# A change to a kernel

A Trainium2 kernel in raw Bass. Each change is traced through the code before it is run; then its result is given, and at the end why.

## The inputs

From the reference program:

~~~python
kernel_name = 'mk_flamingo_gated_d2_seqx_r4_58bd3a'
~~~

The reference program's inputs, by name, type and shape:

~~~text
x: float32 [8, 100, 512]
ctx_2048: float32 [8, 361, 512]
g_xattn: float32 [2]
g_ffn: float32 [2]
L0_xattn_wq: float32 [512, 2048]
L0_xattn_wk: float32 [512, 512]
L0_xattn_wv: float32 [512, 512]
L0_xattn_wo: float32 [2048, 512]
L0_xattn_wk_ctx: float32 [512, 512]
L0_xattn_wv_ctx: float32 [512, 512]
L0_xattn_q_norm_w: float32 [128]
L0_xattn_k_norm_w: float32 [128]
L0_ffn_w_fc: float32 [1280, 512]
L0_ffn_w_proj: float32 [512, 1280]
L1_xattn_Wq: float32 [512, 512]
L1_xattn_bq: float32 [512]
L1_xattn_Wkv: float32 [512, 1024]
L1_xattn_bkv: float32 [1024]
L1_xattn_Wp: float32 [512, 512]
L1_xattn_bp: float32 [512]
L1_ffn_gate_w: float32 [16, 512]
L1_ffn_w1: float32 [16, 512, 352]
L1_ffn_w2: float32 [16, 352, 512]
L1_ffn_sw1: float32 [1, 512, 352]
L1_ffn_sw2: float32 [1, 352, 512]
~~~

## The kernel

This version passes the check below. Parts that the changes do not touch are left out, as marked.

~~~python
from contextlib import ExitStack
import concourse.bass as bass
from concourse import mybir
F32 = mybir.dt.float32
BF16 = mybir.dt.bfloat16
ALU = mybir.AluOpType
ACT = mybir.ActivationFunctionType
AX = mybir.AxisListType.X
NB, T, D = 8, 100, 512
SC = 361
KC = D // 128
CROWS = (128, 128, 105)
NC = len(CROWS)
COFF = (0, 128, 256)
HQ, HKV, HD = 16, 4, 128
# ... lines 16 to 21 left out
FH = 1280
FC = FH // 128
HALF = NB // 2
H1, D1 = 16, 32
# ... lines 26 to 37 left out
def layer0_attention(nc, env, x, ctxT, wq, wk, wv, wo, wkc, wvc, qw, kw, cos, sin, gates):
    X, ident, gate = env["X"], env["ident"], env["gate"]
    with ExitStack() as ctx:
        def sb(name, shape, dt=F32):
            return ctx.enter_context(nc.sbuf_tensor("a_" + name, shape, dt))
        def ps(name, shape, dt=F32):
            return ctx.enter_context(nc.psum_tensor("a_" + name, shape, dt))
        def sem(name):
            return ctx.enter_context(nc.semaphore("a_" + name))
        wq_sb = sb("wq", [128, KC, HQ * HD])
# ... lines 48 to 51 left out
        xn, xnT = sb("xn", [T, D]), sb("xnT", [128, KC, T])
# ... lines 53 to 70 left out
        identb, mask = sb("identb", [T, T], BF16), sb("mask", [T, T], BF16)
        mx, nm = sb("mx", [T, HQ]), sb("nm", [T, HQ])
        den, rden = sb("den", [T, HQ]), sb("rden", [T, HQ])
# ... lines 74 to 78 left out
        pT = [ps(f"pT{i}", [128, 512]) for i in range(2)]
# ... lines 80 to 93 left out
        s_full, nm_ready = sem("s_full"), sem("nm_ready")
# ... lines 95 to 105 left out
        def _(sp):
            sp.dma_start(X[0:T], x.rearrange("b p d -> p b d")).then_inc(x_in, 16)
# ... lines 108 to 128 left out
        def _(pe):
            def piece(u, j, first=False):
# ... lines 131 to 149 left out
                if j <= KS or j == VS:
                    pe.wait_ge(piece_dve, DVEP * u + XT + 1)
                    n, lhs = T, [xnT[:, c, :] for c in range(KC)]
                else:
                    k = j - (K0 if j < VS else V0)
                    pe.wait_ge(ctx_in, 16 * (u + 1))
                    n, lhs = CROWS[k], [ctx_sb[:, c, COFF[k]:COFF[k] + CROWS[k]] for c in range(KC)]
# ... lines 157 to 186 left out
            def scores(b, h):
# ... lines 188 to 191 left out
                nc.tensor.matmul(pS[h % 2][0:T, SC:KEYS0], identb[:], mask[:], start=False, stop=True)\
                    .then_inc(s_full, 1)
# ... lines 194 to 210 left out
            def project_out(b, g):
                pe.wait_ge(av_done, 1 + HKV * b + g + 1)
                if g == 0:
                    pe.wait_ge(wo_in, 16)
                    pe.wait_ge(y_done, b + 1)
                for h in range(REP * g, REP * g + REP):
                    mm = nc.tensor.matmul(pY[0:T, :], aT[:, h, :], wo_sb[:, h, :], start=(h == 0), stop=(h == HQ - 1))
                if g == HKV - 1:
                    mm.then_inc(y_full, 1)
# ... lines 220 to 232 left out
            pe.sem_inc(pv_full, 2)
# ... lines 234 to 241 left out
        def _(act):
# ... lines 243 to 249 left out
            def batch(b, more):
                for g in range(HKV):
                    act.wait_ge(turn_full, TURNS * b + g + 1)
                    nc.scalar.copy(qT[:, REP * g:REP * (g + 1), :],
                                   pT[g % 2][:, 0:REP * T].rearrange("p (r t) -> p r t", r=REP)).then_inc(turn_free, 1)
                act.wait_ge(piece_dve, DVEP * b + DVEP)
                nc.scalar.activation(qsr[:], qss[:], ACT.Sqrt, bias=eps_rms[0:T, :])
                nc.scalar.activation(ksr[:], kss[:], ACT.Sqrt, bias=eps_rms[:, :]).then_inc(sqrt_done, 1)
                for j in range(VS, VS + 4):
# ... lines 259 to 261 left out
                    nc.scalar.copy(v_sb[0:n, c, :], pR[j % 2][0:n, :]).then_inc(piece_act, 1)
                for g in range(HKV):
                    act.wait_ge(turn_full, TURNS * b + 4 + g + 1)
                    nc.scalar.copy(kT[:, g, :], pT[g % 2][:, 0:KEYS0]).then_inc(turn_free, 1)
                for i in range(HQ + 2):
                    if i < HQ:
                        act.wait_ge(nm_ready, HQ * b + i + 1)
                        nc.scalar.activation(P[:, i % 3, :], pS[i % 2][0:T, 0:KEYS0], ACT.Exp, bias=nm[:, i:i + 1],
                                             scale=qscale[:, i:i + 1], accum_out=den[:, i:i + 1]).then_inc(exp_done, 1)
                    if more and SLOT.get(i, XT) != XT:
                        squares(b + 1, SLOT[i])
                    if i >= 2:
# ... lines 274 to 277 left out
                        nc.scalar.copy(PTs[:, h // REP % 2, :, h % REP * T:(h % REP + 1) * T],
                                       pT[h % 2][:, 0:4 * T].rearrange("p (c t) -> p c t", c=4)).then_inc(turn_free, 1)
            act.sem_inc(turn_free, 2)
            act.sem_inc(exp_done, 2)
# ... lines 282 to 284 left out
            nc.scalar.activation(std[:], mv[:, :, 1:2], ACT.Sqrt, bias=eps_ln[0:T, :]).then_inc(std_ready, 1)
# ... lines 286 to 291 left out
        def _(dve):
# ... lines 293 to 295 left out
            def rotate(dst, j, c_ap, s_ap):
# ... lines 297 to 305 left out
                nc.vector.tensor_tensor(dst, t1[:], t2[:], ALU.add).then_inc(piece_dve, 1)
# ... lines 307 to 329 left out
            def batch(b, more):
# ... lines 331 to 346 left out
                for i in range(HQ + 5):
                    if i < HQ:
                        dve.wait_ge(s_full, HQ * b + i + 1)
# ... lines 350 to 372 left out
                nc.vector.scalar_tensor_tensor(X[0:T, b, :], pY[0:T, :], gate[0:T, 0:1], X[0:T, b, :],
                                               ALU.mult, ALU.add).then_inc(y_done, 1)
            dve.sem_inc(av_done, 1)
            dve.sem_inc(y_done, 1)
# ... lines 377 to 383 left out
            dve.sem_inc(gate_ready, 1)
# ... lines 385 to 395 left out
            dve.sem_inc(var_ready, 1)
# ... lines 397 to 406 left out
def layer0_ffn(nc, env, w_fcT, w_projT):
    X, ident, gate = env["X"], env["ident"], env["gate"]
    N = HALF * T
    with ExitStack() as ctx:
        def sb(name, shape, dt=F32):
            return ctx.enter_context(nc.sbuf_tensor("b_" + name, shape, dt))
        def ps(name, shape, dt=F32):
            return ctx.enter_context(nc.psum_tensor("b_" + name, shape, dt))
        def sem(name):
            return ctx.enter_context(nc.semaphore("b_" + name))
        wf, wp = sb("wf", [128, KC * FH]), sb("wp", [128, FC * D])
# ... lines 418 to 421 left out
        mean, thr, nthr, scale = sb("mean", [128, 2]), sb("thr", [128, 2]), sb("nthr", [128, 2]), sb("scale", [128, 1])
# ... lines 423 to 435 left out
        q_ready = sem("q_ready")
# ... lines 437 to 451 left out
        def _(pe):
# ... lines 453 to 463 left out
            pe.wait_ge(q_ready, 1)
            pe.wait_ge(xlo_ready, NB)
            with pe.Fori(0, 2) as f:
# ... lines 467 to 475 left out
                pe.wait_ge(q_ready, 2)
# ... lines 477 to 487 left out
        def _(act):
            act.sem_inc(relu_ready, 2)
            act.wait_ge(var_ready, 1)
            nc.scalar.activation(std[:], mv[:, :, 1:2], ACT.Sqrt, bias=eps[:]).then_inc(std_ready, 1)
# ... lines 492 to 509 left out
            with act.Fori(0, 2) as f:
                for m in range(FC + 2):
# ... lines 512 to 515 left out
                    if 1 <= m <= FC:
                        act.wait_ge(sq_ready, 2 + FC * f + m)
                        nc.scalar.copy(hp[:, 0, m - 1, :], hid[:, (m - 1) % 2, :]).then_inc(hi_ready, 1)
                    if m >= 2:
                        act.wait_ge(rest_ready, 2 + FC * f + m - 1)
                        nc.scalar.copy(hp[:, 1, m - 2, :], rest[:, (m - 2) % 2, :]).then_inc(mid_ready, 1)
        @block.vector
        def _(dve):
            dve.sem_inc(o_done, 2)
# ... lines 525 to 531 left out
            dve.sem_inc(var_ready, 1)
# ... lines 533 to 569 left out
            for i, (w, q) in enumerate(((wf, qf), (wp, qp))):
# ... lines 571 to 573 left out
                nc.vector.scalar_tensor_tensor(q[:].rearrange("p c n -> p (c n)"), w[:], thr[:, i:i + 1], below[:],
                                               ALU.is_gt, ALU.subtract).then_inc(q_ready, 1)
                dve.drain()
            dve.sem_inc(sq_ready, 2)
            dve.sem_inc(rest_ready, 2)
            dve.sem_inc(lo_ready, 2)
            with dve.Fori(0, 2) as f:
# ... lines 581 to 597 left out
                for j in range(HALF):
                    dve.wait_ge(o_full, HALF * f + j + 1)
                    nc.vector.scalar_tensor_tensor(X[0:T, HALF * f + j, :], pO[j % 2][0:T, :], scale[0:T, :],
                                                   X[0:T, HALF * f + j, :], ALU.mult, ALU.add).then_inc(o_done, 1)
# ... lines 602 to 609 left out
def layer1_context(nc, env, ctxT, Wkv, bkv):
    X, mv, rstd = env["X"], env["mv"], env["rstd"]
    K3T, V, vstep = env["K3T"], env["V"], env["vstep"]
    NCH = NB * NC
    with ExitStack() as ctx:
        def sb(name, shape, dt=F32):
            return ctx.enter_context(nc.sbuf_tensor("c_" + name, shape, dt))
        def ps(name, shape, dt=F32):
            return ctx.enter_context(nc.psum_tensor("c_" + name, shape, dt))
        def sem(name):
            return ctx.enter_context(nc.semaphore("c_" + name))
# ... lines 621 to 624 left out
        Vf = sb("Vf", [128, NCH, D])
        bias = sb("bias", [128, 2 * D])
        kb, kq, rest = sb("kb", [128, D]), sb("kq", [128, D]), sb("rest", [128, D])
        absv = sb("absv", [128, D])
        amax, step, inv = sb("amax", [128, H1]), sb("step", [128, H1]), sb("inv", [128, H1])
        k3 = sb("k3", [128, 2, H1, 3 * D1], BF16)
        vmax, vall, vinv = sb("vmax", [128, D]), sb("vall", [128, D]), sb("vinv", [128, D])
        stats, std, eps = sb("stats", [T, 6]), sb("std", [T, NB, 1]), sb("eps", [T, 1])
        identb = env["identb"]
        pK = [ps(f"pK{i}", [128, 512]) for i in range(2)]
        pV = [ps(f"pV{i}", [128, 512]) for i in range(2)]
        pT = [[ps(f"pT{i}{j}", [128, 512]) for j in range(2)] for i in range(2)]
# ... lines 637 to 650 left out
        def _(sp):
# ... lines 652 to 654 left out
            sp.dma_start(bias[:], bkv.partition_broadcast(128)).then_inc(bias_in, 16)
            with sp.Fori(1, NB // 2) as w:
# ... lines 657 to 660 left out
        def _(pool):
            nc.gpsimd.memset(identb[:], 0.0)
            pool.drain()
            nc.gpsimd.affine_select(out=identb[:], in_=identb[:], compare_op=ALU.not_equal, fill=1.0, base=0,
# ... lines 665 to 668 left out
        def _(pe):
            def turn(w, k):
# ... lines 671 to 673 left out
                for j in range(2):
                    out = pT[k % 2][j][:].bitcast(BF16)
                    for r in range(8):
                        mm = nc.tensor.transpose(out[0:96, r * 128:r * 128 + n], k3[0:n, k % 2, 8 * j + r, :],
                                                 identb[0:n, 0:n])
                mm.then_inc(turned, 1)
            pe.sem_inc(turned, 2)
            pe.wait_ge(w_in, 16)
            pe.wait_ge(ident_ready, 1)
            with pe.Fori(0, NB // 2) as w:
                for k in range(BODY):
# ... lines 685 to 689 left out
                    for half, out in ((0, pK[k % 2]), (1, pV[k % 2])):
                        for d in range(KC):
                            mm = nc.tensor.matmul(out[0:n, :], ctx_sb[i][:, d, COFF[c]:COFF[c] + n],
                                                  wkv[:, d, half * D:(half + 1) * D], start=(d == 0), stop=(d == KC - 1))
# ... lines 694 to 698 left out
        def _(act):
            act.sem_inc(copied, 4)
            act.wait_ge(var_ready, 1)
            nc.scalar.activation(std[:], mv[:, :, 1:2], ACT.Sqrt, bias=eps[:]).then_inc(std_ready, 1)
            with act.Fori(0, NB // 2) as w:
                for k in range(BODY + 1):
                    if k < BODY:
# ... lines 706 to 708 left out
                        nc.scalar.copy(k3[0:n, k % 2, :, 0:D1], kq[0:n, :].rearrange("p (h d) -> p h d", d=D1))\
# ... lines 710 to 714 left out
                        nc.scalar.copy(k3[0:n, k % 2, :, D1:2 * D1], rest[0:n, :].rearrange("p (h d) -> p h d", d=D1))\
                            .then_inc(mid_ready, 1)
                    if k >= 1:
# ... lines 718 to 721 left out
                        for j in range(2):
                            nc.scalar.copy(K3T[:, 8 * j:8 * j + 8, bass.ds(at, n)],
                                           pT[q % 2][j][:].bitcast(BF16).rearrange("p (r t) -> p r t", t=128)[0:96, :, 0:n])\
                                .then_inc(copied, 1)
        @block.vector
        def _(dve):
            dve.sem_inc(kv_read, 2)
            dve.sem_inc(lo_ready, 1)
# ... lines 730 to 733 left out
            for b in range(NB):
                nc.vector.bn_stats(stats[:], X[0:T, b, :])
# ... lines 736 to 738 left out
            dve.sem_inc(var_ready, 1)
            dve.wait_ge(std_ready, 1)
            nc.vector.reciprocal(rstd[:], std[:])
            with dve.Fori(0, NB // 2) as w:
                for k in range(BODY):
                    i, c = k // NC, k % NC
                    n = CROWS[c]
                    heads = lambda t: t[0:n, :].rearrange("p (h d) -> p h d", d=D1)
                    wide = lambda t: t[0:n, :].unsqueeze(2).to_broadcast([n, H1, D1])
                    dve.wait_ge(kv_full, BODY * w + k + 1)
                    nc.vector.tensor_tensor(kb[0:n, :], pK[k % 2][0:n, :], bias[0:n, 0:D], ALU.add)
                    dve.drain()
                    nc.vector.tensor_reduce(amax[0:n, :], heads(kb), AX, ALU.max, apply_absolute_value=True)
                    dve.drain()
                    fake_quant_steps(nc, dve, amax[0:n, :], step[0:n, :], inv[0:n, :])
                    nc.vector.tensor_tensor(heads(kb), heads(kb), wide(inv), ALU.mult)
                    dve.drain()
                    nc.vector.tensor_scalar(kb[0:n, :], kb[0:n, :], MAGIC, -MAGIC, ALU.add, ALU.add)
                    dve.drain()
                    nc.vector.tensor_tensor(heads(kq), heads(kb), wide(step), ALU.mult).then_inc(kq_ready, 1)
                    ch = 2 * NC * w + NC * i + c
                    nc.vector.tensor_tensor(Vf[0:n, ch, :], pV[k % 2][0:n, :], bias[0:n, D:2 * D], ALU.add)\
                        .then_inc(kv_read, 1)
                    dve.drain()
                    dve.wait_ge(hi_ready, BODY * w + k + 1)
                    nc.vector.tensor_tensor(heads(rest), heads(kq), k3[0:n, k % 2, :, 0:D1], ALU.subtract)\
                        .then_inc(rest_ready, 1)
                    dve.wait_ge(abs_ready, BODY * w + k + 1)
                    nc.vector.tensor_tensor(vmax[0:n, :], absv[0:n, :], vmax[0:n, :], ALU.max)
                    dve.drain()
                    dve.wait_ge(mid_ready, BODY * w + k + 1)
                    nc.vector.tensor_tensor(k3[0:n, k % 2, :, 2 * D1:3 * D1], heads(rest), k3[0:n, k % 2, :, D1:2 * D1],
                                            ALU.subtract).then_inc(lo_ready, 1)
            dve.drain()
            dve.sem_inc(vmax_ready, 1)
            dve.wait_ge(vall_ready, 1)
            fake_quant_steps(nc, dve, vall[:], vstep[:], vinv[:])
            with dve.Fori(0, NB) as b:
                for c in range(NC):
                    n = CROWS[c]
                    v = Vf[0:n, NC * b + c, :]
                    nc.vector.tensor_tensor(v, v, vinv[0:n, :], ALU.mult)
                    dve.drain()
                    nc.vector.tensor_scalar(V[0:n, NC * b + c, :], v, MAGIC, -MAGIC, ALU.add, ALU.add)
def layer1_attention(nc, env, Wq, bq, Wp, bp):
    X, gate, ident, identb, mv, rstd = (env[k] for k in ("X", "gate", "ident", "identb", "mv", "rstd"))
    K3T, V, vstep = env["K3T"], env["V"], env["vstep"]
    PARTS = 3
    PW = -(-KEYS1 // PARTS)
    PIECE = [(s * PW, min(KEYS1, (s + 1) * PW) - s * PW) for s in range(PARTS)]
# ... lines 789 to 794 stand in the diff
        def ps(name, shape, dt=F32):
            return ctx.enter_context(nc.psum_tensor("d_" + name, shape, dt))
        def sem(name):
            return ctx.enter_context(nc.semaphore("d_" + name))
        wq, wp = sb("wq", [128, KC, D]), sb("wp", [128, KC, D])
        bq_sb, bp_sb = sb("bq", [T, D]), sb("bp", [T, D])
        xn, xnT = sb("xn", [T, D]), sb("xnT", [128, KC, T])
        qb = sb("qb", [T, D])
        amax, qinv = sb("amax", [T, H1]), sb("qinv", [T, H1])
# ... lines 804 to 821 stand in the diff
        rounded = sem("rounded")
        t_full = [sem("t0_full"), sem("t1_full")]
        t_free = [sem("t0_free"), sem("t1_free")]
# ... lines 825 to 851 stand in the diff
            return bank
        @block.sync
        def _(sp):
            sp.dma_start(wq[:], Wq.rearrange("(c p) n -> p c n", p=128)).then_inc(w_in, 16)
            sp.dma_start(bq_sb[:], bq.partition_broadcast(T)).then_inc(bias_in, 16)
            sp.dma_start(bp_sb[:], bp.partition_broadcast(T)).then_inc(bias_in, 16)
            sp.dma_start(wp[:], Wp.rearrange("(c p) n -> p c n", p=128)).then_inc(w_in, 16)
        @block.tensor
        def _(pe):
            def take(at, base, name):
                bank, k = at[name]
                pe.wait_ge(t_free[bank], base + k + 1)
                return bank
            def turn_x(at, base, t):
                bank = take(at, base, "x")
                pe.wait_ge(xn_ready, t + 1)
# ... lines 868 to 891 stand in the diff
                    n = min(512, keys - a)
                    mm = nc.tensor.matmul(pS[s][0:T, a:a + n], Q3T[:, h, :], K3T[:, h, key + a:key + a + n],
                                          start=True, stop=True)
                mm.then_inc(s_full[s], 1)
            def turn_probs(at, base, t, h, g):
                if g == 0:
                    pe.wait_ge(rounded, 2 + H1 * t + h + 1)
                bank = take(at, base, ("t", h, g))
                out = pT[bank][:].bitcast(BF16)
                for r in range(G):
                    ch = G * g + r
                    key = SC * (ch // NC) + COFF[ch % NC]
                    mm = nc.tensor.transpose(out[:, r * T:(r + 1) * T], I[:, h % 2, key:key + 128], identb[0:T, 0:T])
                mm.then_inc(t_full[bank], 1)
            def values(at, base, t, h):
                bank, k = at[("t", h, 2)]
                pe.wait_ge(t_free[bank], 1 + base + k + 1)
                bank = take(at, base, ("v", h))
                for ch in range(NCH):
                    n = CROWS[ch % NC]
                    mm = nc.tensor.matmul(pT[bank][0:T, 0:D1], IT[0:n, h % 2, ch, :], V[0:n, ch, h * D1:(h + 1) * D1],
                                          start=(ch == 0), stop=(ch == NCH - 1))
                mm.then_inc(t_full[bank], 1)
            def slot(at, base, t, h, new=None):
                for g in range(PARTS):
                    if new:
# ... lines 918 to 958 stand in the diff
                bank = full(act, at, base, "x")
# ... lines 960 to 981 stand in the diff
            def copy_probs(at, base, t, h):
                for g in range(3):
# ... lines 984 to 1035 stand in the diff
                fake_quant_steps(nc, dve, amax[:], qnew[:], qinv[:], SCALE)
                nc.vector.tensor_tensor(heads(qb), heads(qb), qinv[:].unsqueeze(2).to_broadcast([T, H1, D1]), ALU.mult)
                dve.drain()
# ... lines 1039 to 1044 stand in the diff
            def maxima(t, h):
                first = PARTS * (h % 2)
                for s, (_, keys) in enumerate(PIECE):
                    dve.wait_ge(s_full[s], H1 * t + h + 1)
# ... lines 1049 to 1056 stand in the diff
                nc.vector.tensor_scalar(I[:, h % 2, 0:KEYS1], E[:, h % 2, :], MAGIC, -MAGIC, ALU.add, ALU.add)\
                    .then_inc(rounded, 1)
            def finish(t):
                nc.vector.tensor_reduce(rden[:], dsum[:], AX, ALU.add)
# ... lines 1061 to 1095 stand in the diff
                nc.vector.memset(I[:, i, KEYS1:KEYS1 + PAD], 0.0)
            dve.wait_ge(bias_in, 32)
# ... lines 1098 to 1112 stand in the diff
    GR, GS = 4, 4
    with ExitStack() as ctx:
        def sb(name, shape, dt=F32):
            return ctx.enter_context(nc.sbuf_tensor("e_" + name, shape, dt))
        def ps(name, shape, dt=F32):
            return ctx.enter_context(nc.psum_tensor("e_" + name, shape, dt))
        def sem(name):
            return ctx.enter_context(nc.semaphore("e_" + name))
        NW = 2
        w1_sb = [sb(f"w1{i}", [128, KC, EH]) for i in range(NW)]
        w2_sb = [sb(f"w2{i}", [128, len(EROWS), D]) for i in range(NW)]
        gw = sb("gw", [128, KC, NE])
        xn = sb("xn", [T, 2, D])
        xT = sb("xT", [128, KC, NB * T])
        hT = sb("hT", [128, 2, len(EROWS), N])
        stats, mv, eps = sb("stats", [T, 6]), sb("mv", [T, NB, 2]), sb("eps", [T, 1])
        std, rstd = sb("std", [T, NB, 1]), sb("rstd", [T, NB, 1])
        score = sb("score", [T, NB, NE])
        pair = sb("pair", [T, NB * GR, 6])
        gscore = sb("gscore", [T, NB, GR])
        grank, gcmp = sb("grank", [T, NB, GR]), sb("gcmp", [T, NB, GR])
        rank, cmp = sb("rank", [T, NB, NE]), sb("cmp", [T, NB, NE])
        total = sb("total", [T, NB, 1])
        weight = sb("weight", [T, NB, NE + 1])
        pH = [ps(f"pH{i}", [128, 512]) for i in range(3)]
        pO = [ps(f"pO{i}", [128, 512]) for i in range(4)]
# ... lines 1139 to 1152 left out
        def number(e, i):
            return e if isinstance(e, int) else NW * e + i
        @block.sync
        def _(sp):
# ... lines 1157 to 1163 left out
            with sp.Fori(1, NE // NW) as w:
# ... lines 1165 to 1170 left out
        def _(pe):
            pe.sem_inc(o_full, OPER)
            for b in range(NB):
# ... lines 1174 to 1176 left out
                for c in range(KC):
                    mm = nc.tensor.transpose(pX[b % 2][:, c * T:(c + 1) * T], xn[:, b % 2, c * 128:(c + 1) * 128],
                                             ident[0:T, 0:T])
# ... lines 1180 to 1187 left out
            def hidden_half(e, i, half):
                if half == 0:
                    pe.wait_ge(w_in[i], 48 * (e // NW + 1) if isinstance(e, int) else 48 * (e + 1))
# ... lines 1191 to 1212 left out
            with pe.Fori(0, NE // NW) as w:
# ... lines 1214 to 1217 left out
        def _(act):
            act.sem_inc(h_ready, 3)
            act.wait_ge(var_ready, 1)
            nc.scalar.activation(std[:], mv[:, :, 1:2], ACT.Sqrt, bias=eps[:]).then_inc(std_ready, 1)
            for b in range(NB):
                act.wait_ge(x_full, b + 1)
                nc.scalar.copy(xT[:, :, b * T:(b + 1) * T], pX[b % 2][:, 0:KC * T].rearrange("p (c t) -> p c t", c=KC))\
# ... lines 1225 to 1237 left out
            with act.Fori(0, NE // NW) as w:
# ... lines 1239 to 1242 left out
        def _(dve):
# ... lines 1244 to 1246 left out
            for b in range(NB):
                nc.vector.bn_stats(stats[:], X[0:T, b, :])
# ... lines 1249 to 1251 left out
            dve.sem_inc(var_ready, 1)
# ... lines 1253 to 1255 left out
            for b in range(NB):
                if b >= 2:
                    dve.wait_ge(x_full, b - 1)
                nc.vector.tensor_scalar(xn[:, b % 2, :], X[0:T, b, :], mv[:, b, 0:1], rstd[:, b, :],
# ... lines 1260 to 1262 left out
            op(nc.vector.tensor_tensor(pair[:, :, 0:3], s4[:, :, 0:3], s4[:, :, 1:4], ALU.add))
            op(nc.vector.tensor_tensor(pair[:, :, 3:5], s4[:, :, 0:2], s4[:, :, 2:4], ALU.add))
            op(nc.vector.tensor_tensor(pair[:, :, 5:6], s4[:, :, 0:1], s4[:, :, 3:4], ALU.add))
            op(nc.vector.tensor_reduce(gscore[:].rearrange("p b g -> p (b g)"), pair[:], AX, ALU.max))
            def rank_of(rank_, cmp_, v, n):
                op(nc.vector.memset(rank_[:], 0.0))
                for j in range(n):
                    if j + 1 < n:
                        nc.vector.tensor_tensor(cmp_[:, :, j + 1:n], v[:, :, j:j + 1].to_broadcast([T, NB, n - j - 1]),
                                                v[:, :, j + 1:n], ALU.is_ge)
                    if j:
                        nc.vector.tensor_tensor(cmp_[:, :, 0:j], v[:, :, j:j + 1].to_broadcast([T, NB, j]),
                                                v[:, :, 0:j], ALU.is_gt)
                    op(nc.vector.memset(cmp_[:, :, j:j + 1], 0.0))
                    op(nc.vector.tensor_tensor(rank_[:], rank_[:], cmp_[:], ALU.add))
            rank_of(grank, gcmp, gscore, GR)
            op(nc.vector.tensor_scalar(grank[:], grank[:], 2.0, None, ALU.is_lt))
            op(nc.vector.tensor_tensor(s4, s4, grank[:].rearrange("p b g -> p (b g)").unsqueeze(2)
                                       .to_broadcast([T, NB * GR, GS]), ALU.mult))
# ... lines 1282 to 1284 left out
            op(nc.vector.tensor_reduce(total[:], score[:], AX, ALU.add))
            op(nc.vector.tensor_scalar(total[:], total[:], 1e-20, None, ALU.add))
            op(nc.vector.reciprocal(total[:], total[:]))
            op(nc.vector.memset(weight[:], 1.0))
            op(nc.vector.tensor_tensor(weight[:, :, 0:NE], score[:], total[:].to_broadcast([T, NB, NE]), ALU.mult))
            op(nc.vector.tensor_scalar(weight[:], weight[:], gate[0:T, 3:4], None, ALU.mult))
            dve.sem_inc(o_done, 4)
            def expert(e, i):
                at = number(e, i)
                for k in range(NB):
                    dve.wait_ge(o_full, OPER + OPER * at + k + 1)
                    nc.vector.scalar_tensor_tensor(X[0:T, k, :], pO[k % 4][0:T, :], weight[:, k, bass.ds(at, 1)],
                                                   X[0:T, k, :], ALU.mult, ALU.add).then_inc(o_done, 1)
                dve.drain()
                dve.sem_inc(w_used[i], 1)
            with dve.Fori(0, NE // NW) as w:
# ... lines 1301 to 1303 left out
def build(nc, dram, out, stop="E"):
    with ExitStack() as ctx:
        X = ctx.enter_context(nc.sbuf_tensor("X", [128, NB, D], F32))
        ident = ctx.enter_context(nc.sbuf_tensor("ident", [128, 128], F32))
        gate = ctx.enter_context(nc.sbuf_tensor("gate", [128, 4], F32))
        env = {"X": X, "ident": ident, "gate": gate}
        layer0_attention(nc, env, dram["x"], dram["ctxT"], dram["wq"], dram["wk"], dram["wv"], dram["wo"],
# ... lines 1311 to 1313 left out
        with ExitStack() as inner:
            def sb(name, shape, dt=F32):
                env[name] = inner.enter_context(nc.sbuf_tensor(name, shape, dt))
            sb("mv", [T, NB, 2])
            sb("rstd", [T, NB, 1])
            sb("identb", [128, 128], BF16)
            sb("vstep", [128, D])
# ... lines 1321 to 1327 left out
def store_out(nc, env, out):
    X = env["X"]
    with ExitStack() as ctx:
# ... lines 1331 to 1333 left out
        def _(sp):
            sp.dma_start(out.rearrange("b p d -> p b d"), X[0:T]).then_inc(stored, 16)
# ... lines 1336 to 1375 left out
~~~

## The check

Each version is built for the chip and then run in the instruction-level simulator with its race detector on. The run must end, and the outputs must be finite and agree with the reference within bounds. A version can fail by a data race, a semaphore race, a deadlock, NaN or inf, wrong values, a read of memory that it has not written, or a refusal by the build. The simulator fills memory that was never written with NaN and refuses most reads of bytes that still belong to an earlier tile.

## Change 1, to the kernel above

~~~diff
--- before.py
+++ after.py
@@ -789,6 +789,8 @@
     LN255 = 5.541263545158426
     SCALE = float(D1) ** -0.5
     NCH, G = NB * NC, 8
+    HEADS = ((0, 6), (6, 11), (11, 16))
+    COLS = [(a * D1, b * D1) for a, b in HEADS]
     with ExitStack() as ctx:
         def sb(name, shape, dt=F32):
             return ctx.enter_context(nc.sbuf_tensor("d_" + name, shape, dt))
@@ -804,18 +806,19 @@
         qnew, qstep, nqstep = sb("qnew", [T, H1]), sb("qstep", [T, H1]), sb("nqstep", [T, H1])
         q3 = sb("q3", [T, H1, 3, D1], BF16)
         Q3T = sb("Q3T", [96, H1, T], BF16)
-        mx, nm, den, rden = sb("mx", [T, 2 * PARTS]), sb("nm", [T, 2]), sb("den", [T, H1, PARTS]), sb("rden", [T, H1, 1])
+        mx, nm, den, rden = sb("mx", [T, 2 * PARTS]), sb("nm", [T, 2, 2]), sb("den", [T, H1, PARTS]), sb("rden", [T, H1, 1])
         dsum = sb("dsum", [T, H1, PARTS])
         top = sb("top", [T, 1])
         E = sb("E", [T, 2, KEYS1])
         PAD = 128 - CROWS[-1]
         I = sb("I", [T, 2, KEYS1 + PAD], BF16)
         IT = sb("IT", [128, 2, NCH, T], BF16)
-        O, OT, y = sb("O", [T, D]), sb("OT", [128, KC, T]), sb("y", [T, D])
+        O, On, OT, y = sb("O", [T, D]), sb("On", [T, D]), sb("OT", [128, KC, T]), sb("y", [T, D])
         pS = [ps(f"pS{s}", [128, 1024]) for s in range(PARTS)]
         pT = [ps(f"pT{i}", [128, 512]) for i in range(2)]
         w_in, bias_in = sem("w_in"), sem("bias_in")
         xn_ready, xnT_ready, q3_ready, q_ready = sem("xn_s"), sem("xnT_s"), sem("q3_s"), sem("q_s")
+        O_read = sem("O_read")
         s_full = [sem(f"s{s}_full") for s in range(PARTS)]
         e_done = [sem(f"e{s}_done") for s in range(PARTS)]
         nm_ready = sem("nm_ready")
@@ -825,27 +828,26 @@
         o_done, O_ready = sem("o_done"), sem("O_ready")
         OT_ready = sem("OT_s")
         block = ctx.enter_context(nc.Block())
-        FIRST = ["x", "q", "q3a", "q3b"]
         LAG = 2
-        def unit(h):
-            return [("t", h, 0), ("t", h, 1), ("t", h, 2), ("v", h)]
-        def order(more):
+        OUT = {4: "o", 5: "y0", 6: "y1", 7: "y2"}
+        NEXT = {8: "x", 9: "q0", 10: "q1", 11: "q2", 14: "q3a", 16: "q3b"}
+        FIRST = ["x", "q0", "q1", "q2", "q3a", "q3b"]
+        LAST = ["last_o", "last_y0", "last_y1", "last_y2"]
+        def extra(i, first, more):
+            return (None if first else OUT.get(i)) or (NEXT.get(i) if more else None)
+        def order(first, more):
             out = []
-            for i in range(LAG, H1):
-                if more and i == 4:
-                    out.append("x")
-                if more and i == 6:
-                    out.append("q")
-                out += unit(i - LAG)
-            if more:
-                out += ["q3a", "q3b"]
-            for h in range(H1 - LAG, H1):
-                out += unit(h)
-            return out + ["o", "y"]
+            for i in range(LAG, H1 + LAG):
+                out += [("t", i - LAG, g) for g in range(PARTS)] + [("v", i - LAG)]
+                if extra(i, first, more):
+                    out.append(extra(i, first, more))
+            return out if more else out + LAST
         def places(names):
             return {name: (n % 2, n // 2) for n, name in enumerate(names)}
-        PER = len(order(True)) // 2
-        assert len(order(True)) % 2 == 0
+        START, PER0, PER = len(FIRST) // 2, len(order(True, True)) // 2, len(order(False, True)) // 2
+        assert len(FIRST) % 2 == 0 and len(order(True, True)) % 2 == 0 and len(order(False, True)) % 2 == 0
+        def uses(t, first, more):
+            return places(order(first, more)), START if first else START + PER0 + PER * (t - 1)
         def full(eng, at, base, name):
             bank, k = at[name]
             eng.wait_ge(t_full[bank], base + k + 1)
@@ -868,24 +870,38 @@
                 for c in range(KC):
                     mm = nc.tensor.transpose(pT[bank][:, c * T:(c + 1) * T], xn[:, c * 128:(c + 1) * 128], ident[0:T, 0:T])
                 mm.then_inc(t_full[bank], 1)
-            def project_q(at, base, t):
-                bank = take(at, base, "q")
-                pe.wait_ge(xnT_ready, t + 1)
+            def project(at, base, name, part, lhs, w):
+                a, b = COLS[part]
+                bank = take(at, base, name)
                 for c in range(KC):
-                    mm = nc.tensor.matmul(pT[bank][0:T, :], xnT[:, c, :], wq[:, c, :], start=(c == 0), stop=(c == KC - 1))
+                    mm = nc.tensor.matmul(pT[bank][0:T, 0:b - a], lhs[:, c, :], w[:, c, a:b], start=(c == 0), stop=(c == KC - 1))
                 mm.then_inc(t_full[bank], 1)
-            def turn_q(at, base, t):
-                pe.wait_ge(q3_ready, t + 1)
-                for j, name in enumerate(("q3a", "q3b")):
-                    bank = take(at, base, name)
-                    out = pT[bank][:].bitcast(BF16)
-                    for r in range(8):
-                        mm = nc.tensor.transpose(out[0:96, r * T:(r + 1) * T],
-                                                 q3[:, 8 * j + r, :, :].rearrange("p a d -> p (a d)"), identb[0:T, 0:T])
-                    mm.then_inc(t_full[bank], 1)
+            def project_q(at, base, t, part):
+                if part == 0:
+                    pe.wait_ge(xnT_ready, t + 1)
+                project(at, base, f"q{part}", part, xnT, wq)
+            def turn_q(at, base, t, j):
+                if j == 0:
+                    pe.wait_ge(q3_ready, t + 1)
+                bank = take(at, base, ("q3a", "q3b")[j])
+                out = pT[bank][:].bitcast(BF16)
+                for r in range(8):
+                    mm = nc.tensor.transpose(out[0:96, r * T:(r + 1) * T],
+                                             q3[:, 8 * j + r, :, :].rearrange("p a d -> p (a d)"), identb[0:T, 0:T])
+                mm.then_inc(t_full[bank], 1)
+            def turn_O(at, base, t, name="o"):
+                pe.wait_ge(O_ready, t + 1)
+                bank = take(at, base, name)
+                for c in range(KC):
+                    mm = nc.tensor.transpose(pT[bank][:, c * T:(c + 1) * T], On[:, c * 128:(c + 1) * 128], ident[0:T, 0:T])
+                mm.then_inc(t_full[bank], 1)
+            def project_O(at, base, t, part, name="y"):
+                if part == 0:
+                    pe.wait_ge(OT_ready, t + 1)
+                project(at, base, f"{name}{part}", part, OT, wp)
             def scores(t, h, s):
-                if h == 0 and s == 0:
-                    pe.wait_ge(q_ready, 2 * (t + 1))
+                if h % 8 == 0 and s == 0:
+                    pe.wait_ge(q_ready, 2 * t + h // 8 + 1)
                 pe.wait_ge(e_done[s], H1 * t + h + 1)
                 key, keys = PIECE[s]
                 for a in range(0, keys, 512):
@@ -918,41 +934,40 @@
                         scores(*new, g)
                     turn_probs(at, base, t, h, g)
                 values(at, base, t, h)
-            def project_out(at, base, t):
-                pe.wait_ge(O_ready, t + 1)
-                bank = take(at, base, "o")
-                for c in range(KC):
-                    mm = nc.tensor.transpose(pT[bank][:, c * T:(c + 1) * T], O[:, c * 128:(c + 1) * 128], ident[0:T, 0:T])
-                mm.then_inc(t_full[bank], 1)
-                bank = take(at, base, "y")
-                pe.wait_ge(OT_ready, t + 1)
-                for c in range(KC):
-                    mm = nc.tensor.matmul(pT[bank][0:T, :], OT[:, c, :], wp[:, c, :], start=(c == 0), stop=(c == KC - 1))
-                mm.then_inc(t_full[bank], 1)
-            def tile(t, more):
-                at, base = places(order(more)), PER * t + len(FIRST) // 2
-                for i in range(LAG, H1):
-                    if more and i == 4:
+            def tile(t, first, more):
+                at, base = uses(t, first, more)
+                for i in range(LAG, H1 + LAG):
+                    new = (t, i) if i < H1 else (t + 1, i - H1)
+                    slot(at, base, t, i - LAG, new if i < H1 or more else None)
+                    use = extra(i, first, more)
+                    if use == "o":
+                        turn_O(at, base, t - 1)
+                    elif use in ("y0", "y1", "y2"):
+                        project_O(at, base, t - 1, int(use[1]))
+                    elif use == "x":
                         turn_x(at, base, t + 1)
-                    if more and i == 6:
-                        project_q(at, base, t + 1)
-                    slot(at, base, t, i - LAG, (t, i))
-                if more:
-                    turn_q(at, base, t + 1)
-                for i in range(LAG):
-                    slot(at, base, t, H1 - LAG + i, (t + 1, i) if more else None)
-                project_out(at, base, t)
+                    elif use in ("q0", "q1", "q2"):
+                        project_q(at, base, t + 1, int(use[1]))
+                    elif use:
+                        turn_q(at, base, t + 1, 0 if use == "q3a" else 1)
+                if not more:
+                    turn_O(at, base, t, "last_o")
+                    for part in range(3):
+                        project_O(at, base, t, part, "last_y")
             pe.wait_ge(w_in, 32)
             at = places(FIRST)
             turn_x(at, 0, 0)
-            project_q(at, 0, 0)
-            turn_q(at, 0, 0)
+            for part in range(3):
+                project_q(at, 0, 0, part)
+            for j in range(2):
+                turn_q(at, 0, 0, j)
             for i in range(LAG):
                 for s in range(PARTS):
                     scores(0, i, s)
-            with pe.Fori(0, NB - 1) as t:
-                tile(t, True)
-            tile(NB - 1, False)
+            tile(0, True, True)
+            with pe.Fori(1, NB - 1) as t:
+                tile(t, False, True)
+            tile(NB - 1, False, False)
         @block.scalar
         def _(act):
             def copy_x(at, base, t):
@@ -960,22 +975,24 @@
                 nc.scalar.copy(xnT[:], pT[bank][:, 0:KC * T].rearrange("p (c t) -> p c t", c=KC)).then_inc(t_free[bank], 1)
                 act.drain()
                 act.sem_inc(xnT_ready, 1)
-            def copy_q(at, base, t):
-                if not (isinstance(t, int) and t == 0):
-                    act.wait_ge(s_full[PARTS - 1], H1 * t)
-                for j, name in enumerate(("q3a", "q3b")):
-                    bank = full(act, at, base, name)
-                    nc.scalar.copy(Q3T[:, 8 * j:8 * j + 8, :],
-                                   pT[bank][:].bitcast(BF16)[0:96, 0:8 * T].rearrange("p (r t) -> p r t", t=T))\
-                        .then_inc(t_free[bank], 1)
+            def copy_q(at, base, t, j):
+                bank = full(act, at, base, ("q3a", "q3b")[j])
+                nc.scalar.copy(Q3T[:, 8 * j:8 * j + 8, :],
+                               pT[bank][:].bitcast(BF16)[0:96, 0:8 * T].rearrange("p (r t) -> p r t", t=T))\
+                    .then_inc(t_free[bank], 1)
                 act.drain()
-                act.sem_inc(q_ready, 2)
+                act.sem_inc(q_ready, 1)
+            def copy_O(at, base, name="o"):
+                bank = full(act, at, base, name)
+                nc.scalar.copy(OT[:], pT[bank][:, 0:KC * T].rearrange("p (c t) -> p c t", c=KC)).then_inc(t_free[bank], 1)
+                act.drain()
+                act.sem_inc(OT_ready, 1)
             def exps(t, h, between=None):
                 act.wait_ge(nm_ready, H1 * t + h + 1)
                 act.wait_ge(rounded, H1 * t + h + 1)
                 for s, (key, keys) in enumerate(PIECE):
                     nc.scalar.activation(E[:, h % 2, key:key + keys], pS[s][0:T, 0:keys], ACT.Exp,
-                                         bias=nm[:, h % 2:h % 2 + 1], scale=qstep[:, h:h + 1],
+                                         bias=nm[:, h % 2, 0:1], scale=nm[:, h % 2, 1:2],
                                          accum_out=den[:, h, s:s + 1]).then_inc(e_done[s], 1)
                     if s == 1 and between:
                         between()
@@ -984,52 +1001,56 @@
                     bank = full(act, at, base, ("t", h, g))
                     nc.scalar.copy(IT[:, h % 2, G * g:G * (g + 1), :].rearrange("p r t -> p (r t)").bitcast(F32),
                                    pT[bank][:, 0:G * T // 2]).then_inc(t_free[bank], 1)
-            def outputs(at, base, t, h):
+            def outputs(at, base, t, h, first=True):
+                if h == 0 and not first:
+                    act.wait_ge(O_read, t)
                 bank = full(act, at, base, ("v", h))
                 nc.scalar.copy(O[:, h * D1:(h + 1) * D1], pT[bank][0:T, 0:D1]).then_inc(t_free[bank], 1)
-            def tile(t, more):
-                at, base = places(order(more)), PER * t + len(FIRST) // 2
-                for i in range(LAG, H1):
-                    if more and i == 4:
+            def tile(t, first, more):
+                at, base = uses(t, first, more)
+                for i in range(LAG, H1 + LAG):
+                    copy_probs(at, base, t, i - LAG)
+                    if i < H1 or more:
+                        new = (t, i) if i < H1 else (t + 1, i - H1)
+                        exps(*new, lambda: outputs(at, base, t, i - LAG, first))
+                    else:
+                        outputs(at, base, t, i - LAG)
+                    use = extra(i, first, more)
+                    if use == "o":
+                        copy_O(at, base)
+                    elif use == "x":
                         copy_x(at, base, t + 1)
-                    copy_probs(at, base, t, i - LAG)
-                    exps(t, i, lambda: outputs(at, base, t, i - LAG))
-                if more:
-                    copy_q(at, base, t + 1)
-                for i in range(LAG):
-                    h = H1 - LAG + i
-                    copy_probs(at, base, t, h)
-                    if more:
-                        exps(t + 1, i, lambda: outputs(at, base, t, h))
-                    else:
-                        outputs(at, base, t, h)
+                    elif use in ("q3a", "q3b"):
+                        copy_q(at, base, t + 1, 0 if use == "q3a" else 1)
                 act.drain()
                 act.sem_inc(o_done, 1)
-                bank = full(act, at, base, "o")
-                nc.scalar.copy(OT[:], pT[bank][:, 0:KC * T].rearrange("p (c t) -> p c t", c=KC)).then_inc(t_free[bank], 1)
-                act.drain()
-                act.sem_inc(OT_ready, 1)
+                if not more:
+                    copy_O(at, base, "last_o")
             for s in range(PARTS):
                 act.sem_inc(e_done[s], 1)
             for i in range(2):
                 act.sem_inc(t_free[i], 1)
             at = places(FIRST)
             copy_x(at, 0, 0)
-            copy_q(at, 0, 0)
+            for j in range(2):
+                copy_q(at, 0, 0, j)
             for i in range(LAG):
                 exps(0, i)
-            with act.Fori(0, NB - 1) as t:
-                tile(t, True)
-            tile(NB - 1, False)
+            tile(0, True, True)
+            with act.Fori(1, NB - 1) as t:
+                tile(t, False, True)
+            tile(NB - 1, False, False)
         @block.vector
         def _(dve):
             heads = lambda t_: t_[:].rearrange("p (h d) -> p h d", d=D1)
             def normalise(t):
                 nc.vector.tensor_scalar(xn[:], X[0:T, t, :], mv[:, t, 0:1], rstd[:, t, :], ALU.subtract, ALU.mult)\
                     .then_inc(xn_ready, 1)
-            def quantise_q(at, base, t):
-                bank = full(dve, at, base, "q")
-                nc.vector.tensor_tensor(qb[:], pT[bank][0:T, :], bq_sb[:], ALU.add).then_inc(t_free[bank], 1)
+            def take_q(at, base, part):
+                a, b = COLS[part]
+                bank = full(dve, at, base, f"q{part}")
+                nc.vector.tensor_tensor(qb[:, a:b], pT[bank][0:T, 0:b - a], bq_sb[:, a:b], ALU.add).then_inc(t_free[bank], 1)
+            def quantise_q():
                 dve.drain()
                 nc.vector.tensor_reduce(amax[:], heads(qb), AX, ALU.max, apply_absolute_value=True)
                 dve.drain()
@@ -1039,6 +1060,7 @@
                 nc.vector.tensor_scalar(q3[:], heads(qb).unsqueeze(2).to_broadcast([T, H1, 3, D1]), MAGIC, -MAGIC,
                                         ALU.add, ALU.add).then_inc(q3_ready, 1)
             def steps(t):
+                dve.drain()
                 nc.vector.tensor_copy(qstep[:], qnew[:])
                 nc.vector.tensor_scalar(nqstep[:], qnew[:], -1.0, None, ALU.mult)
                 dve.drain()
@@ -1049,8 +1071,9 @@
                     nc.vector.tensor_reduce(mx[:, first + s:first + s + 1], pS[s][0:T, 0:keys], AX, ALU.max)
                 dve.drain()
                 nc.vector.tensor_reduce(top[:], mx[:, first:first + PARTS], AX, ALU.max)
-                dve.drain()
-                nc.vector.tensor_scalar(nm[:, h % 2:h % 2 + 1], top[:], nqstep[:, h:h + 1], LN255, ALU.mult, ALU.add)\
+                nc.vector.tensor_copy(nm[:, h % 2, 1:2], qstep[:, h:h + 1])
+                dve.drain()
+                nc.vector.tensor_scalar(nm[:, h % 2, 0:1], top[:], nqstep[:, h:h + 1], LN255, ALU.mult, ALU.add)\
                     .then_inc(nm_ready, 1)
             def rounds(t, h):
                 dve.wait_ge(e_done[PARTS - 1], 1 + H1 * t + h + 1)
@@ -1061,35 +1084,49 @@
                 dve.drain()
                 nc.vector.reciprocal(rden[:], rden[:])
                 dve.wait_ge(o_done, t + 1)
-                nc.vector.tensor_tensor(O[:], O[:], vstep[0:T, :], ALU.mult)
-                dve.drain()
-                nc.vector.tensor_tensor(heads(O), heads(O), rden[:].to_broadcast([T, H1, D1]), ALU.mult)\
+                nc.vector.tensor_tensor(On[:], O[:], vstep[0:T, :], ALU.mult).then_inc(O_read, 1)
+                dve.drain()
+                nc.vector.tensor_tensor(heads(On), heads(On), rden[:].to_broadcast([T, H1, D1]), ALU.mult)\
                     .then_inc(O_ready, 1)
-            def tile(t, more):
-                at, base = places(order(more)), PER * t + len(FIRST) // 2
-                for i in range(LAG, H1):
-                    if more and i == 6:
-                        quantise_q(at, base, t + 1)
-                    maxima(t, i)
-                    rounds(t, i - 1)
-                    if more and i == 2:
+            def add_O(at, base, t, part, name="y"):
+                a, b = COLS[part]
+                bank = full(dve, at, base, f"{name}{part}")
+                nc.vector.tensor_tensor(y[:, a:b], pT[bank][0:T, 0:b - a], bp_sb[:, a:b], ALU.add).then_inc(t_free[bank], 1)
+                dve.drain()
+                nc.vector.scalar_tensor_tensor(X[0:T, t, a:b], y[:, a:b], gate[0:T, 1:2], X[0:T, t, a:b], ALU.mult, ALU.add)
+            def tile(t, first, more):
+                at, base = uses(t, first, more)
+                for i in range(LAG, H1 + LAG):
+                    if i == H1:
+                        nc.vector.tensor_copy(dsum[:, 0:H1 - 1, :], den[:, 0:H1 - 1, :])
+                        if more:
+                            steps(t + 1)
+                    if i < H1:
+                        maxima(t, i)
+                    elif more:
+                        maxima(t + 1, i - H1)
+                    if i == LAG and not first:
+                        finish(t - 1)
+                    if i <= H1:
+                        rounds(t, i - 1)
+                    elif more:
+                        rounds(t + 1, i - 1 - H1)
+                    if i == H1:
+                        nc.vector.tensor_copy(dsum[:, H1 - 1:H1, :], den[:, H1 - 1:H1, :])
+                    if i == LAG and more:
                         normalise(t + 1)
-                dve.wait_ge(e_done[PARTS - 1], 1 + H1 * t + H1)
-                nc.vector.tensor_copy(dsum[:], den[:])
-                if more:
-                    steps(t + 1)
-                    maxima(t + 1, 0)
-                rounds(t, H1 - 1)
-                if more:
-                    maxima(t + 1, 1)
-                    rounds(t + 1, 0)
-                else:
+                    use = extra(i, first, more)
+                    if use in ("y0", "y1", "y2"):
+                        add_O(at, base, t - 1, int(use[1]))
+                    elif use in ("q0", "q1", "q2"):
+                        take_q(at, base, int(use[1]))
+                        if use == "q2":
+                            quantise_q()
+                if not more:
                     dve.drain()
-                finish(t)
-                bank = full(dve, at, base, "y")
-                nc.vector.tensor_tensor(y[:], pT[bank][0:T, :], bp_sb[:], ALU.add).then_inc(t_free[bank], 1)
-                dve.drain()
-                nc.vector.scalar_tensor_tensor(X[0:T, t, :], y[:], gate[0:T, 1:2], X[0:T, t, :], ALU.mult, ALU.add)
+                    finish(t)
+                    for part in range(3):
+                        add_O(at, base, t, part, "last_y")
                 dve.drain()
             dve.sem_inc(rounded, 2)
             for i in range(2):
@@ -1098,15 +1135,18 @@
             dve.drain()
             normalise(0)
             at = places(FIRST)
-            quantise_q(at, 0, 0)
+            for part in range(3):
+                take_q(at, 0, part)
+            quantise_q()
             dve.drain()
             steps(0)
             maxima(0, 0)
             maxima(0, 1)
             rounds(0, 0)
-            with dve.Fori(0, NB - 1) as t:
-                tile(t, True)
-            tile(NB - 1, False)
+            tile(0, True, True)
+            with dve.Fori(1, NB - 1) as t:
+                tile(t, False, True)
+            tile(NB - 1, False, False)
 def layer1_moe(nc, env, gate_wT, w1, w2):
     X, gate, ident = env["X"], env["gate"], env["ident"]
     N = HALF * T
~~~

### Trace

1. The hunks in order.
   - HEADS and COLS: three column parts, (0,192), (192,352), (352,512).
   - Buffers: `nm` becomes [T,2,2], `On` [T,D] is new, `O_read` is a new semaphore.
   - Schedule: OUT, NEXT, FIRST, LAST, `extra`, `order`, `uses`, and bases START, PER0, PER for banks `pT[0..1]`.
   - PE: `project` in parts, `turn_q` per half, `turn_O`, `project_O`. The `q_ready` wait is split, and the output of tile t-1 moves into tile t.
   - ACT: `copy_q` per half loses its `s_full` wait. `copy_O` is new, `exps` takes its scale from `nm`, and `outputs` waits on `O_read`.
   - DVE: `take_q`, `steps` with a leading drain, `maxima` also writing nm[...,1], `finish` into `On`, `add_O`, and `dsum` copied in two pieces.
   - Loops: tile 0 is peeled, then Fori(1, 7), then tile 7.

2. Do the bank counts carry over between tiles? `order` runs i=2..17, giving 16*4=64 uses. Tile 0 adds 6 (x,q0,q1,q2,q3a,q3b) for 70, and middle tiles add 4 more for 74. FIRST has 6. So START=3, PER0=35, PER=37. Bases are 3 for tile 0, 38 for tile 1, 75 for tile 2 and 38+37*6=260 for tile 7. All three totals are even, so each tile begins on bank 0. The counts agree.

3. Prologue: x is bank 0 k=0, q0 bank 1 k=0, q1 bank 0 k=1, q2 bank 1 k=1, q3a bank 0 k=2, q3b bank 1 k=2. `take` needs t_free >= k+1 with one initial increment. q1 therefore waits for ACT's copy of x, q2 for DVE's read of q0, q3a for q1's read, and q3b for q2's. DVE's three `take_q` calls precede `quantise_q`, which opens with a drain. The parts tile 0..512 of `qb` exactly.

4. Can the mixed ACT and DVE increments of `t_free` satisfy a wrong wait? PE refills a bank only after the previous use is freed, and a consumer frees only after `t_full`, so increments on one bank form a chain. `values` waits for t2's free, and its take waits for t1's, while t0 was freed before t2 was taken. Closed, also when an extra follows `v`.

5. Does the interleaving deadlock? Take i=9 in a middle tile. PE issues scores(t,9), transposes of head 7, values(7), then q0. q0's bank was last used by ("t",7,2), already freed. DVE does maxima(9), rounds(8), then waits for q0. PE's path to q0 needs exps(8), rounds(7) and ACT's copy_probs(7), all before that DVE wait. ACT's exps(9) needs only maxima(9), already issued. y0 at i=5 needs `OT_ready` from ACT at i=4, which needs `turn_O` after PE's i=4 slot, which needs `finish` at DVE i=2. No cycle.

6. `finish(t-1)` in tile t waits o_done >= t, given by ACT at the end of tile t-1. ACT gets there through exps(t,1), which needs maxima(t,1) (DVE i=17 of tile t-1) and rounded >= 16t+2, given by rounds(t-1,15) at i=16. `outputs` for h=0 then waits O_read >= t inside exps(t,2), after maxima(t,2) has been issued ahead of `finish(t-1)`. Tile 1 waits for 1, tile 7 for 7. Both are reached, and that wait covers the overwrite of `O`.

7. Is `Q3T` overwritten early now that the `s_full` wait has gone? Half 0 is written at ACT i=14, after scores of heads 0..7. Half 1 is written at i=16, after exps(t,15), whose nm_ready follows `s_full` of head 15. Readers: head 0 waits 2t+1, head 8 waits 2t+2. With 2 after the prologue, tile 1 head 0 needs 3 and gets it at i=14 of tile 0, head 8 needs 4 and gets it at i=16. Each increment follows a drain.

8. `nm`: the scale column is copied after the reduction into `top`, then a drain, then the bias write carrying `nm_ready`. So both columns have landed. The old reader of that slot is exps(h-2). PE's scores(h) waited for exps(h-1) on all three pieces before `s_full`, so the overwrite is safe. ACT no longer reads `qstep`; `steps(t+1)` drains before and after writing it, and maxima(t+1,0) follows. The [T,1] pointer operands suit the ScalarE rule on bias and scale.

9. `den`: at i=16 DVE copies heads 0..14 before maxima(t+1,0). Head 14's sums are complete from rounds(t,14) at i=15. exps(t+1,0) needs nm_ready from the later maxima, whose drains follow the copy. Head 15 is copied after rounds(t,15) has waited for its exp, and ACT writes den[:,15] only in the next tile. The tile's final drain, or the explicit one in the last tile, stands before `finish` reads `dsum`. The whole of `dsum` is written.

10. `On` gets its first write in `finish`; the second multiply is behind a drain and carries `O_ready`. Its old PE readers preceded the y parts that DVE consumed in the previous tile. `OT` is rewritten at i=4, after the y2 matmul of the tile before. `xnT` at i=8 and `q3` at i=11 follow in the same way from later PE fills. The Trainium skill states that matmuls complete in program order. `xn` at i=2 was last transposed before x and q were consumed.

11. Output indices: `turn_O(t-1)` waits O_ready >= t, `project_O` waits OT_ready >= t, and `add_O` updates X tile t-1 by column part. Each y slice is drained before use. Tile 7 handles tile 6 at i=4..7, then LAST handles tile 7 with counts 8. The names last_o and last_y0..2 match between `order` and the callers on all three engines.

12. Does `On` overflow SBUF? Shared: X 16384, ident 512, gate 16, K3T 92416, `scratch` (which holds V as bf16) 27936, vstep 2048, mv/rstd/identb 352: 139664. This phase: weights and biases 20480, xn/xnT/qb 5696, q3/Q3T 6272, E 23104, I 11644, IT 9600, O/On/OT/y 7744, small ones about 812: 85352, total 225016. The allocation lines of K3T and `scratch` are left out. The context phase holds the same shared set and 73728 printed bytes (Vf 49152, bias 4096, four D rows 8192, k3 6144, vmax/vall/vinv 6144) besides small ones, with `wkv` and two `ctx_sb` as views of `scratch`. Those views add nothing, so it needs less than 85352. So that phase does not vouch for this one, but the kernel before the change builds and this phase adds only about 2056 bytes to it (`On` 2048, `nm` 8), so this one likely fits. PSUM stays at 3*2+2=8 banks.

13. The riskiest new access is the overwrite of `O` by tile t's outputs while `finish(t-1)` still reads it. `act.wait_ge(O_read, t)` closes it, and the increment rides on the only DVE read of `O`. The split `den` copy is next and also holds. Values are the same arithmetic in smaller column parts. The forecast is that the check is met.

Verdict before the run: it passes the check (chance of passing: 88 in 100).

### Result

The version passed the check.

## Why change 1 passed

A near version failed with a data race:

~~~text
RaceCondition: Single-core race (core 0)
WRITE(d_nqstep) without proper synchronization with prior op READ(d_nqstep) which is DVE instruction #1496, but this WRITE is only synchronized with DVE instructions through #1495.
Prior Instruction I-8043 : DVE TensorScalarPtr out=[dt.float32@d_nm_set+2:[[4, 100], [1, 1]]] in=[dt.float32@d_top_set:[[1, 100], [1, 1]], dt.float32@d_nqstep_set+15:[[16, 100], [1, 1]], 5.541263545158426] op0=AluOpType.mult reverse0=False op1=AluOpType.add reverse1=False apply_transpose=False is_tensor_scalar_addr=False is_scalar_tensor_tensor=False is_tensor_tensor_scan=False negate_second_output=False  update:S[d_nm_ready]++1
[cut]
~~~

From that version to this one:

~~~diff
--- before.py
+++ after.py
@@ -1061,4 +1061,5 @@
                                         ALU.add, ALU.add).then_inc(q3_ready, 1)
             def steps(t):
+                dve.drain()
                 nc.vector.tensor_copy(qstep[:], qnew[:])
                 nc.vector.tensor_scalar(nqstep[:], qnew[:], -1.0, None, ALU.mult)
~~~

The easiest place to break was the rewrite of `nqstep` for the next tile. At i = 15, `maxima(t, 15)` ends with a `tensor_scalar` that reads `nqstep[:, h:h + 1]`, and no drain follows it there. `rounds(t, 14)` waits only for head 14's exponentials. At i = 16 come the first `dsum` copy and `steps(t + 1)`, which overwrites all of `nqstep`.

In the old kernel, `dve.wait_ge(e_done[PARTS - 1], 1 + H1 * t + H1)` stood before `steps`. Head 15's exponentials first wait for the `nm_ready` raised by that very read, so the wait ordered it. The change drops this wait; the same wait in `rounds(t, 15)` stands only behind `steps`. The leading `dve.drain()` in `steps` takes over.

The near version differs only by lacking that drain. Its message names the write of `d_nqstep` against a read at `d_nqstep_set+15` with output `d_nm_set+2`. That is head 15, slot 1, bias column. The write was synchronized only through #1495, one instruction short of the read, #1496.

The rule comes from the message: a Vector write must be synchronized with an earlier Vector read of the same bytes. The `qstep` read sits before the last drain inside `maxima`, so it was already ordered. Whether the undrained overwrite would harm a chip is not run.

The trace in hindsight. The forecast was right. No step's conclusion was refuted by the run. Step 5 does say that ACT's exps(9) "needs only maxima(9)", which leaves out `act.wait_ge(rounded, H1 * t + h + 1)`. That wait needs rounds(7), which the same step already counts as done, so its finding of no cycle stands.

Step 8 comes closest. It says `steps(t+1)` "drains before and after writing it", but speaks of `qstep`. It never names `maxima(t, 15)` reading `nqstep`, nor the `e_done` wait that no longer stands before `steps`. The line that protects was seen; the risk it closes was not. Step 13 ranked the overwrite of `O` highest instead; its closure holds, since the only Vector read of `O` raises `O_read`.

Step 12 rested on left-out allocations of `K3T` and `scratch`. Its sums recount to 139664 and 85352, and the result settles that the build accepts the space. The pass also settles, in the simulator, the bank counts of step 2 and the interleaving of step 5.

To carry over. When a software-pipelined rewrite moves or drops a semaphore wait that stood before an in-place update of shared scalars, check which earlier same-engine read that wait had ordered, here the last head's read of `nqstep`, and whether a drain now stands between.
